# A change to a kernel

A Trainium2 kernel in Tile. Each change is traced through the code before it is run; then its result is given, and at the end why.

## The inputs

From the reference program:

~~~python
kernel_name = 'mk_conv_seq_d4_conv_nhwc128_d1afa3'
~~~

The reference program's inputs, by name, type and shape:

~~~text
x: float32 [4, 64, 64, 128]
L0_conv_qkv_w: float32 [128, 384]
L0_conv_qkv_b: float32 [384]
L0_conv_proj_w: float32 [128, 128]
L0_conv_proj_b: float32 [128]
L0_conv_rpb: float32 [4, 13, 13]
L0_conv_g1_w: float32 [128, 64]
L0_conv_g1_b: float32 [64]
L0_conv_g2_w: float32 [64, 1]
L0_conv_g2_b: float32 [1]
L1_conv_gn_scale: float32 [128]
L1_conv_gn_bias: float32 [128]
L1_conv_wq: float32 [128, 128]
L1_conv_bq: float32 [128]
L1_conv_wk: float32 [128, 128]
L1_conv_bk: float32 [128]
L1_conv_wv: float32 [128, 128]
L1_conv_bv: float32 [128]
L1_conv_wo: float32 [128, 128]
L1_conv_bo: float32 [128]
L2_conv_W_left: float32 [128, 128]
L2_conv_b_left: float32 [128]
L2_conv_W_right: float32 [128, 128]
L2_conv_b_right: float32 [128]
L2_conv_W_gate: float32 [128, 128]
L2_conv_b_gate: float32 [128]
L2_conv_W_eq: float32 [128, 128]
L2_conv_b_eq: float32 [128]
L2_conv_W_out: float32 [128, 128]
L2_conv_b_out: float32 [128]
L2_conv_ln_scale: float32 [128]
L2_conv_ln_bias: float32 [128]
L3_conv_Win: float32 [128, 512]
L3_conv_conv_w: float32 [256, 1, 3, 3]
L3_conv_conv_b: float32 [256]
L3_conv_Wxproj: float32 [256, 10]
L3_conv_dt_weight: float32 [4, 256, 8]
L3_conv_A_log: float32 [1024, 1]
L3_conv_D_param: float32 [1024]
L3_conv_dt_bias: float32 [1024]
L3_conv_gamma: float32 [256]
L3_conv_beta: float32 [256]
L3_conv_Wout: float32 [256, 128]
~~~

## The kernel

This version passes the check below. Parts that the changes do not touch are left out, as marked.

~~~python
from contextlib import ExitStack
import concourse.bass as bass
import concourse.tile as tile
from concourse import mybir
from concourse.masks import make_identity
from concourse._compat import with_exitstack
F32 = mybir.dt.float32
AF = mybir.ActivationFunctionType
ALU = mybir.AluOpType
AX = mybir.AxisListType
PSUM = bass.MemoryType.PSUM
DRAM = bass.MemoryType.DRAM
P = 128
B, H, W, C = 4, 64, 64, 128
L = H * W
NT = L // P
BR, BC = 8, 16
CH = 512
NCH = L // CH
HEADS, HD, KS = 4, 32, 7
NEG = -1.0e30
GH = 64
DI = 256
RANK = 8
NDBL = RANK + 2
MA = {}
MB = {}
COL = {}
ROW = {}
def _layout(into, parts):
    at = 0
    for name, n in parts:
        into[name] = (at, at + n)
        at += n
    return at
NMA = _layout(MA, [("qkv", 384), ("proj", 128), ("g1", GH), ("wq", 128), ("wk", 128), ("right", 128), ("gate", 128),
                   ("out", 128), ("group", 128), ("wv", 128), ("wo", 128), ("left", 128), ("eq", 128), ("cmask", 64)])
NMB = _layout(MB, [("win", 512), ("wout", 256), ("wx", 2 * NDBL)])
NCOL = _layout(COL, [("bq0", 1), ("bk0", 1), ("g1b", 1), ("g2w", 1), ("gn_s", 1), ("gn_b", 1), ("bq", 1), ("bk", 1),
                     ("b_left", 1), ("b_right", 1), ("b_gate", 1), ("b_eq", 1), ("ln_s", 1), ("ln_b", 1),
                     ("conv_b", 2), ("a_log", 8), ("d", 8), ("dt_b", 8), ("gamma", 2), ("beta", 2)])
NROW = _layout(ROW, [("bv0", 128), ("proj_b", 128), ("b_out", 128), ("g2b", 1), ("bv", 128), ("bo", 128)])
RC = CH // W
SC = 2 * CH
class Early:
    pass
def region(n, dy, dx):
    return max(0, -dy - RC * n), min(RC, H - dy - RC * n), max(0, -dx), min(W, W - dx)
@with_exitstack
def conv_seq(ctx, tc, x, mata, matb, cols, rows, rpb, dtw, convw, sel, out):
# ... lines 51 to 53 left out
    dram = ctx.enter_context(tc.tile_pool(name="dram", bufs=1, space=DRAM))
    const = ctx.enter_context(tc.tile_pool(name="const", bufs=1))
    x3_d = [dram.tile([P, L], F32, name=f"x3_d{b}") for b in range(B)]
    def stored(name):
        return [[dram.tile([P, L], F32, name=f"{name}{b}_{f}") for f in range(2)] for b in range(B)]
    ub_d, zf_d = stored("ub_d"), stored("zf_d")
    dbl_d = [dram.tile([NDBL, L], F32, name=f"dbl_d{b}") for b in range(B)]
    ct_d = [dram.tile([1, L], F32, name=f"ct_d{b}") for b in range(B)]
    gw_d, bw_d = dram.tile([P, 2, C], F32, name="gw_d"), dram.tile([P, C], F32, name="bw_d")
    y_d = [
        [
            [[dram.tile([P, SC], F32, name=f"y{t}_{b}{f}{n}") for n in range(L // SC)] for f in range(2)]
# ... lines 66 to 69 left out
    ident = const.tile([P, P], F32, name="ident")
    make_identity(nc, ident)
    col = const.tile([P, NCOL], F32, name="col")
    nc.sync.dma_start(col, cols)
    def cl(name, i=0, n=1, p=P):
        a = COL[name][0] + i
        return col[0:p, a:a + n]
    dt = const.tile([P, DI], F32, name="dt")
    nc.sync.dma_start(dt, dtw)
    na = const.tile([P, 2 * B], F32, name="na")
    nc.scalar.activation(na, cl("a_log", n=2 * B), AF.Exp)
    nc.vector.tensor_scalar(na, na, -1.0, None, ALU.mult)
    big = ctx.enter_context(tc.tile_pool(name="big", bufs=1))
    def ring(shape, name):
        return big.tile(shape, F32, name=name, tag="ring", bufs=5)
# ... lines 85 to 90 left out
):
    nc = tc.nc
    wp = ctx.enter_context(tc.tile_pool(name="wa", bufs=1))
    tmp = ctx.enter_context(tc.tile_pool(name="tmp", bufs=2))
    sml = ctx.enter_context(tc.tile_pool(name="sml", bufs=3))
    psp = ctx.enter_context(tc.tile_pool(name="psA", bufs=1, space=PSUM))
    def ps_s(shape, name):
        return psp.tile(shape, F32, name=name, tag="s", bufs=4)
    def ps_t(shape, name):
        return psp.tile(shape, F32, name=name, tag="t", bufs=2)
    def ps_o(shape, name):
        return psp.tile(shape, F32, name=name, tag="o", bufs=2)
    nma, nrow = MA["wv"][0], ROW["bv"][0]
    ma = wp.tile([P, nma], F32, name="ma")
    nc.sync.dma_start(ma, mata[:, 0:nma])
    row = wp.tile([P, nrow], F32, name="row")
# ... lines 107 to 110 left out
    def m(name, p=P):
        a, e = MA[name]
        return ma[0:p, a:e] if e <= nma else once[0:p, a - nma:e - nma]
    def rw(name, tiles=None):
        a, e = ROW[name]
        r = row[:, a:e] if e <= nrow else once[:, NMA - nma + a - nrow:NMA - nma + e - nrow]
        return r if tiles is None else r.unsqueeze(1).to_broadcast([P, tiles, r.shape[-1]])
    def load_x(b, xt=None, tiles=(0, NT)):
        if xt is None:
            xt = ring([P, NT, C], f"x_{b}")
        src = xf[b].rearrange("(r w) c -> r w c", w=W)
        for j in range(*tiles):
            r, c = BR * (j // 4), BC * (j % 4)
            nc.sync.dma_start(xt[:, j, :], src[r:r + BR, c:c + BC, :])
        return xt
    x_next = load_x(0, tiles=(0, 8))
    cols_of = (19, 22, 19)
    t_d = [dram.tile([BC, HEADS, 2 * KS - 1, n], F32, name=f"t_d{k}") for k, n in enumerate(cols_of)]
    queues = [nc.sync, nc.gpsimd]
    def dma(dst, src):
        queues.reverse()
        return queues[0].dma_start(dst, src)
    neg = tmp.tile([4 * BC, (2 * KS - 1) * 22], F32, name="neg", tag="c512", bufs=9)
# ... lines 134 to 148 left out
    win = wp.tile([P, 2 * DI], F32, name="win")
    nc.sync.dma_start(win, matb[:, MB["win"][0]:MB["win"][1]])
    wx = wp.tile([P, 2, HD], F32, name="wx")
    nc.gpsimd.memset(wx, 0.0)
    cc = wp.tile([P, 2, 9], F32, name="cc0")
# ... lines 154 to 157 left out
    kept_row = wp.tile([P, 2, W], F32, name="kept_row")
    w_le = wp.tile([P, P], F32, name="w_le")
    nc.vector.tensor_tensor(w_le, m("left"), m("eq"), ALU.add)
    b_le = wp.tile([P, 1], F32, name="b_le")
    nc.vector.tensor_tensor(b_le, cl("b_left"), cl("b_eq"), ALU.add)
    b_rs = wp.tile([P, 1], F32, name="b_rs")
    nc.vector.tensor_scalar(b_rs, cl("b_right"), float(W), None, ALU.mult)
    ng2b = wp.tile([P, 1], F32, name="ng2b")
    nc.vector.tensor_scalar(ng2b, rw("g2b"), -1.0, None, ALU.mult)
    sbq0 = wp.tile([P, 1], F32, name="sbq0")
    nc.vector.tensor_scalar(sbq0, cl("bq0"), HD ** -0.5, None, ALU.mult)
    ones = wp.tile([P, P], F32, name="ones")
    nc.vector.memset(ones, 1.0)
    wv_t = tmp.tile([P, P], F32, name="wv_t", tag="c512", bufs=9)
    wvo = wp.tile([P, P], F32, name="wvo")
    vrow = wp.tile([P, C], F32, name="vrow")
    bqk = wp.tile([P, 2], F32, name="bqk")
    spread = tmp.tile([P, 2, P], F32, name="spread", tag="c512", bufs=9)
# ... lines 176 to 193 left out
    def transpose_tiles(src, j0, dst, evac):
        pt = ps_t([P, 4, P], "pt")
        for k in range(4):
            nc.tensor.transpose(pt[:, k, :], src[:, j0 + k, :], ident)
        evac(dst, pt.rearrange("p k t -> p (k t)"))
    def reach(at, n, size):
        first = min(max(at - KS // 2, 0), size - KS)
        return first, min(max(at + n - 1 - KS // 2, 0), size - KS) + KS - first
    def edge(at, n, size):
        return 0 if at == 0 else 2 if at + n == size else 1
    def in_blocks(t, n=4):
        return t.rearrange("p (r b c) -> p r b c", b=n, c=BC)
    v_d = [dram.tile([L, C], F32, name=f"v_d{b}") for b in range(B)]
    edge_d = {}
    def fill_bias(dst, rv, cv, at):
        nk, d = cols_of[cv], dst.rearrange("p (h k) -> p h k", h=HEADS)
        src = t_d[cv].rearrange("q h d k -> q h (d k)")
        first = reach(at, BR, H)[0]
        for qr in range(BR):
            start = reach(at + qr, 1, H)[0]
            to, fr = start - first, start - (at + qr) + KS - 1
            dma(d[BC * qr:BC * qr + BC, :, to * nk:(to + KS) * nk], src[:, :, fr * nk:(fr + KS) * nk])
    def edge_bias(rv):
        t = wp.tile([P, HEADS * 11 * 60], F32, name="be", tag="be")
        if rv in edge_d:
            nc.sync.dma_start(t, edge_d[rv])
        else:
# ... lines 221 to 226 left out
            edge_d[rv] = dram.tile([P, HEADS * 11 * 60], F32, name=f"edge_d{rv}")
            nc.sync.dma_start(edge_d[rv], t)
        return t
    def bias_tiles():
        return [wp.tile([P, HEADS * 14 * n], F32, name=f"bias_m{k}", tag=f"bm{k}") for k, n in enumerate(cols_of)]
    bias_m = bias_tiles()
    bias_d = [dram.tile([P, HEADS * 14 * n], F32, name=f"bias_d{k}") for k, n in enumerate(cols_of)]
# ... lines 234 to 241 left out
    def layer_0(b, xt, edge_t):
        qT = big.tile([P, NT, P], F32, name=f"qT0_{b}", tag="qT")
        kT = big.tile([P, H, W], F32, name=f"kT0_{b}", tag="kT")
        vs = big.tile([P, 30, C], F32, name=f"v0_{b}", tag="v")
        hT = ring([P, L], f"hT_{b}")
        st = sml.tile([P, NCH, 6], F32, name="st1", tag="st1", bufs=1)
        gate = sml.tile([P, NT], F32, name="gate", tag="gate", bufs=2)
        q0, k0, v0 = (MA["qkv"][0] + C * k for k in range(3))
        def pin(ins):
            return tc.keep_in_program_order(ins)
        part_of = {}
        def take_in(n, part):
# ... lines 254 to 257 left out
            if part == 0:
# ... lines 259 to 261 left out
                x = part_of[n] = tmp.tile([P, CH], F32, name="xT", tag="xT", bufs=4)
# ... lines 263 to 276 left out
            elif part == 2:
# ... lines 278 to 281 left out
                vt = tmp.tile([P, 4, C], F32, name="vt", tag="c512", bufs=9)
                pin(nc.vector.tensor_tensor(vt, pv, rw("bv0", 4), ALU.add))
                nc.sync.dma_start(v_d[b][CH * n:CH * n + CH, :].rearrange("(k p) c -> p k c", p=P), vt)
            else:
# ... lines 286 to 288 left out
                g1 = tmp.tile([GH, 4, P], F32, name="g1", tag="g1")
# ... lines 290 to 293 left out
        def gate_of(n):
            g1 = part_of.pop(n)
            pg2 = ps_o([P, 4], "pg2")
            for k in range(4):
                pin(nc.tensor.matmul(pg2[:, k:k + 1], lhsT=g1[:, k, :], rhs=cl("g2w", p=GH), start=True, stop=True))
            g = gate[:, 4 * n:4 * n + 4]
            pin(nc.scalar.activation(g, pg2, AF.Exp, bias=ng2b, scale=-1.0))
            pin(nc.vector.tensor_scalar(g, g, 1.0, None, ALU.add))
            pin(nc.vector.reciprocal(g, g))
        def hand_on(n):
            pt = ps_t([P, 4, P], "pt")
            for k in range(4):
                pin(nc.tensor.transpose(pt[:, k, :], xt[:, 4 * n + k, :], ident))
            h = hT[:, bass.ts(n, CH)]
            pin(nc.scalar.copy(h, pt.rearrange("p k t -> p (k t)")))
            pin(nc.vector.bn_stats(st[:, n, :], h))
        def bias_in(i):
            gb = tmp.tile([P, C], F32, name="gb", tag="gb")
            nc.gpsimd.tensor_scalar(gb, rw("proj_b"), gate[:, i:i + 1], 1.0, ALU.mult, ALU.mult)
            nc.gpsimd.tensor_tensor(xt[:, i, :], xt[:, i, :], gb, ALU.add)
        trios, blocks, edges = {}, {}, {0: edge_t}
        def score(i):
# ... lines 316 to 338 left out
            mx = sml.tile([P, HEADS], F32, name="mx0", tag="mx0", bufs=4)
# ... lines 340 to 354 left out
        def soften(i, heads):
            k = blocks[i]
            if heads[0] == 0:
                k.sm = sml.tile([P, HEADS], F32, name="sm0", tag="sm0", bufs=4)
            for h in heads:
                pin(nc.scalar.activation(
                    k.pr[:, h], k.pr[:, h], AF.Exp, bias=k.mx[:, h:h + 1], accum_out=k.sm[:, h:h + 1]
                ))
        def normalise(i):
            k = blocks[i]
            pin(nc.vector.reciprocal(k.sm, k.sm))
            for h in range(HEADS):
                nc.gpsimd.tensor_scalar(k.pr[:, h], k.pr[:, h], k.sm[:, h:h + 1], 1.0, ALU.mult, ALU.mult)
            k.prT = []
        def by_key(i, g, evac):
            k = blocks[i]
            if g < len(k.tiles):
                at, n, _ = k.tiles[g]
                pt = ps_t([P, HEADS, P], "pt0")
                for h in range(HEADS):
                    pin(nc.tensor.transpose(pt[0:n, h, :], k.pr[:, h, at:at + n], ident))
                prT = tmp.tile([P, HEADS, P], F32, name="prT0", tag="c512", bufs=9)
                pin(evac(prT[0:n], pt[0:n]))
                k.prT.append(prT)
        def value(i):
            k = blocks[i]
            po = ps_o([P, P], "po0")
            for g, (at, n, slot) in enumerate(k.tiles):
                for h in range(HEADS):
                    hp = slice(HD * h, HD * h + HD)
                    pin(nc.tensor.matmul(
                        po[hp, :], lhsT=vs[0:n, slot, hp], rhs=k.prT[g][0:n, h, :],
                        start=(g == 0), stop=(g == len(k.tiles) - 1),
                    ))
            k.oT = tmp.tile([P, P], F32, name="oT0", tag="oT")
            pin(nc.scalar.copy(k.oT, po))
        def project(i):
            k = blocks.pop(i)
            pp = ps_o([P, C], "pp0")
            pin(nc.tensor.matmul(pp, lhsT=k.oT, rhs=m("proj"), start=True, stop=True))
            pin(nc.vector.scalar_tensor_tensor(xt[:, i, :], pp, gate[:, i:i + 1], xt[:, i, :], ALU.mult, ALU.add))
# ... lines 396 to 423 left out
    def layer_1(b, xt, hT, st, between):
        mv = sml.tile([P, 2], F32, name="mv1", tag="mv1", bufs=1)
# ... lines 426 to 428 left out
        gm = sml.tile([P, 1], F32, name="gm", tag="gm", bufs=1)
        nc.vector.tensor_copy(gm, pm)
        dv = sml.tile([P, 1], F32, name="dv", tag="dv", bufs=1)
        nc.vector.tensor_tensor(dv, mv[:, 0:1], gm, ALU.subtract)
        vv = sml.tile([P, 1], F32, name="vv", tag="vv", bufs=1)
# ... lines 434 to 436 left out
        sd = sml.tile([P, 1], F32, name="sd", tag="sd", bufs=1)
        nc.vector.tensor_scalar(sd, pvar, 1e-6, None, ALU.add)
        nc.scalar.activation(sd, sd, AF.Sqrt)
        ga = sml.tile([P, 1], F32, name="ga", tag="ga", bufs=1)
        nc.vector.reciprocal(ga, sd)
        nc.vector.tensor_tensor(ga, ga, cl("gn_s"), ALU.mult)
        qT = big.tile([P, L], F32, name=f"qT1_{b}", tag="qT")
        kT = big.tile([P, L], F32, name=f"kT1_{b}", tag="kT")
        v = big.tile([P, NT, C + 1], F32, name=f"v1_{b}", tag="v")
# ... lines 446 to 461 left out
        G = 4
        class Block:
            pass
        def start(i):
            k = Block()
            k.st = ring([P, NT, P], "st")
            k.mx = tmp.tile([P, 2 * G, P], F32, name="mx1", tag="mx1")
            return k
        def score(i, k, g):
            ps = ps_s([P, G, P], "sc1")
            for r in range(G):
                nc.tensor.matmul(
                    ps[:, r, :], lhsT=kT[:, bass.ts(G * g + r, P)], rhs=qT[:, bass.ts(i, P)], start=True, stop=True
                )
            nc.scalar.copy(k.st[:, G * g:G * g + G, :], ps)
            if g == 3:
                nc.vector.tensor_tensor(k.mx, k.st[:, 0:8, :], k.st[:, 8:16, :], ALU.max)
            elif g in (5, 7):
                nc.vector.tensor_tensor(k.mx, k.mx, k.st[:, 4 * g - 4:4 * g + 4, :], ALU.max)
        def fold(k):
            mx = k.mx
            for n in (4, 2, 1):
                nc.vector.tensor_tensor(mx[:, 0:n, :], mx[:, 0:n, :], mx[:, n:2 * n, :], ALU.max)
        def soften(k):
# ... lines 486 to 488 left out
            nm = sml.tile([P, 1], F32, name="nm1", tag="nm1")
            nc.vector.tensor_reduce(nm, pt, AX.X, ALU.max, negate=True)
            dm = tmp.tile([P, P], F32, name="dm1", tag="dm1")
# ... lines 492 to 498 left out
        def value(k, g):
            if g == 0:
                k.po = ps_o([P, C + 1], "po1")
            for j in range(G * g, G * g + G):
                nc.tensor.matmul(k.po, lhsT=k.st[:, j, :], rhs=v[:, j, :], start=(j == 0), stop=(j == NT - 1))
        def finish(i, k):
            ri = sml.tile([P, 1], F32, name="ri1", tag="ri1")
            nc.vector.reciprocal(ri, k.po[:, C:C + 1])
            nc.vector.scalar_tensor_tensor(xt[:, i, :], k.po[:, 0:C], ri, xt[:, i, :], ALU.mult, ALU.add)
        blocks = {}
        for i in range(NT + 2):
# ... lines 510 to 522 left out
            between(i)
    def by_block(t, order):
        return t.rearrange("p (b r c) -> p " + order, b=4, c=BC)
    eps = wp.tile([P, 1], F32, name="eps2")
    nc.vector.memset(eps, 1e-5)
    fresh = {}
    def layer_2(b, xt):
        kept = {}
        def turn(n):
            xT = tmp.tile([P, CH], F32, name="x2T", tag="c512", bufs=9)
            transpose_tiles(xt, 4 * n, xT, nc.scalar.copy)
            rs = sml.tile([P, CH // W], F32, name="rs", tag="rs")
            nc.vector.tensor_reduce(rs, by_block(xT, "r b c"), AX.XY, ALU.add)
            kept[n] = xT, rs
        def mix(n):
# ... lines 538 to 540 left out
            rt = sml.tile([P, CH // W], F32, name="rt", tag="rt")
            nc.vector.tensor_scalar(rt, pr, b_rs, None, ALU.add)
            pg = ps_s([P, CH], "pg2")
            nc.tensor.matmul(pg, lhsT=m("gate"), rhs=xT, start=True, stop=True)
            sg = tmp.tile([P, CH], F32, name="sg", tag="c512", bufs=9)
# ... lines 546 to 548 left out
            o1 = tmp.tile([P, CH], F32, name="o1", tag="c512", bufs=9)
# ... lines 550 to 556 left out
        def add(n):
# ... lines 558 to 563 left out
            mv = sml.tile([P, 4, 2], F32, name="mv2", tag="mv2")
            for k in range(4):
                st = sml.tile([P, 6], F32, name="st2", tag="st2")
                nc.vector.bn_stats(st, xt[:, 4 * n + k, :])
                nc.vector.bn_aggr(mv[:, k, :], st)
            rd = sml.tile([P, 4], F32, name="rd2", tag="rd2")
# ... lines 570 to 572 left out
        def norm(n):
# ... lines 574 to 578 left out
            if stays:
                x3 = fresh[n] = tmp.tile([P, CH], F32, name="x3k", tag="g1")
            else:
                x3 = tmp.tile([P, CH], F32, name="x3", tag="c512", bufs=9)
# ... lines 583 to 591 left out
    def by_image_rows(t):
        return t.rearrange("p (i j) -> p i j", j=W)
    def front(b):
        xh = wp.tile([P, 2, 2, RC + 2, W], F32, name="xh", tag="be")
        accs = [wp.tile([P, 2, CH], F32, name=f"acc{k}", tag=f"bm{2 * k}") for k in range(2)]
        u0 = wp.tile([P, 2, CH], F32, name="u0", tag="bm1")
        x_of, parts_of, sums, u_of = {}, [], {}, {}
        def at_end(i, n):
            return i == B - 1 and n >= 4
        def by_product(i, n):
            return n == 3 or at_end(i, n)
        def load(i, n):
            if at_end(i, n):
                x_of[i, n] = fresh.pop(n)
                return
            x = x_of[i, n] = tmp.tile([P, CH], F32, name="xc", tag="g1")
            nc.sync.dma_start(x, x3_d[i][:, bass.ts(n, CH)])
        def project(i, n):
            me = n & 1
            for f in range(2):
                pi = ps_s([P, CH], "pi")
                nc.tensor.matmul(pi, lhsT=win[:, P * f:P * f + P], rhs=x_of[i, n], start=True, stop=True)
                nc.scalar.copy(xh[:, me, f, 1:RC + 1, :], by_image_rows(pi))
            if n == 4 and i < b:
                nc.gpsimd.tensor_copy(xh[:, me, :, 0, :], kept_row)
            elif n > 0:
                nc.gpsimd.tensor_copy(xh[:, me, :, 0, :], xh[:, 1 - me, :, RC, :])
                nc.gpsimd.tensor_copy(xh[:, 1 - me, :, RC + 1, :], xh[:, me, :, 1, :])
        def project_row(i, n):
            me = n & 1
            x = tmp.tile([P, W], F32, name="xr", tag="oT")
            nc.sync.dma_start(x, x3_d[i][:, CH * n:CH * n + W])
            pi = ps_t([P, 2, W], "pr3")
            for f in range(2):
                nc.tensor.matmul(pi[:, f, :], lhsT=win[:, P * f:P * f + P], rhs=x, start=True, stop=True)
            nc.scalar.copy(xh[:, 1 - me, :, RC + 1, :], pi)
            nc.gpsimd.tensor_copy(kept_row, xh[:, 1 - me, :, RC, :])
        def silu(i, n, to, of):
            ins = nc.scalar.activation(to, of, AF.Silu)
            if not at_end(i, n):
                tc.keep_in_program_order(ins)
        def gate(i, n):
            x = x_of.pop((i, n))
            for f in range(2):
                pz = ps_s([P, CH], "pz")
                nc.tensor.matmul(pz, lhsT=win[:, DI + P * f:DI + P * f + P], rhs=x, start=True, stop=True)
                zf = tmp.tile([P, CH], F32, name="zf", tag="c512", bufs=9)
                silu(i, n, zf, pz)
                nc.sync.dma_start(zf_d[i][f][:, bass.ts(n, CH)], zf)
        def tap(n, f, dy, dx):
            r0, r1, c0, c1 = region(n, dy, dx)
            t = 3 * (dy + 1) + dx + 1
            acc = by_image_rows(accs[n & 1][:, f, :])[:, r0:r1, c0:c1]
            return acc, xh[:, n & 1, f, 1 + r0 + dy:1 + r1 + dy, c0 + dx:c1 + dx], cc[:, f, t:t + 1]
        def begin(n, f):
            acc, x, c = tap(n, f, 0, 0)
            nc.scalar.activation(acc, x, AF.Identity, bias=cl("conv_b", f), scale=c)
        def taps(i, n):
            v = (1, 0) if n < NCH - 1 else (-1, 0)
            gp, ve = [v, (-1, 1), (1, -1), (1, 1)], [(-v[0], 0), (0, -1), (0, 1), (-1, -1)]
            return (gp[:2], ve + gp[2:]) if (i, n) == (B - 1, NCH - 1) else (gp, ve)
        def multiply(i, n, f, which):
            for k in which:
                dy, dx = taps(i, n)[0][k]
                acc, x, c = tap(n, f, dy, dx)
                if k == 0:
                    sums[n, f] = tmp.tile([P, CH], F32, name="gsum", tag="c512", bufs=9)
                    nc.scalar.activation(by_image_rows(sums[n, f]), x, AF.Copy, scale=c)
                else:
                    p = tmp.tile([P, CH], F32, name="tp", tag="xT", bufs=4)
                    p = by_image_rows(p)[:, 0:acc.shape[1], 0:acc.shape[2]]
                    nc.scalar.activation(p, x, AF.Copy, scale=c)
                    parts_of.append((i, n, f, k, p))
        def add_parts():
            for i, n, f, k, p in parts_of:
                of = taps(i, n)[0]
                r0, r1, c0, c1 = region(n, *of[k])
                a = by_image_rows(sums[n, f])[:, r0:r1, c0:c1]
                nc.gpsimd.tensor_tensor(a, a, p, ALU.add)
                if k == len(of) - 1:
                    acc = accs[n & 1][:, f, :]
                    nc.gpsimd.tensor_tensor(acc, acc, sums.pop((n, f)), ALU.add)
            parts_of.clear()
        def add_taps(i, n, f):
            for dy, dx in taps(i, n)[1]:
                acc, x, c = tap(n, f, dy, dx)
                nc.vector.scalar_tensor_tensor(acc, x, c, acc, ALU.mult, ALU.add)
        def diagonals():
            dg = x_of["dg"] = ring([P, 2, 9, P], "dg")
            for f in range(2):
                for t in range(9):
                    nc.gpsimd.tensor_scalar(dg[:, f, t, :], ident, cc[:, f, t:t + 1], None, ALU.mult)
        def convolve_by_pe(i, n, f):
            ps = ps_o([P, CH], "pc3")
            sums.setdefault(n, []).append(ps)
            order = [(0, 0)] + [(dy, dx) for dy in (-1, 0, 1) for dx in (-1, 0, 1) if (dy, dx) != (0, 0)]
            for k, (dy, dx) in enumerate(order):
                r0, r1, c0, c1 = region(n, dy, dx)
                nc.tensor.matmul(
                    by_image_rows(ps)[:, r0:r1, c0:c1], lhsT=x_of["dg"][:, f, 3 * (dy + 1) + dx + 1, :],
                    rhs=xh[:, n & 1, f, 1 + r0 + dy:1 + r1 + dy, c0 + dx:c1 + dx], start=(k == 0), stop=(k == 8),
                )
        def activate(i, n, apart=False):
            if apart:
                u_of[i, n] = [tmp.tile([P, CH], F32, name="u1", tag="c512", bufs=9) for _ in range(2)]
                for f in range(2):
                    if (i, n) in ((B - 1, 5), (B - 1, 6)):
                        nc.scalar.activation(u_of[i, n][f], sums[n][f], AF.Silu, bias=cl("conv_b", f))
                    else:
                        silu(i, n, u_of[i, n][f], accs[n & 1][:, f, :])
            else:
                u_of[i, n] = [u0[:, f, :] for f in range(2)]
                silu(i, n, u0, accs[n & 1])
        def sum_of(i, n, f, b):
            at = L - CH * (n + 1) if i & 1 else CH * n
            return y_d[(i ^ b) >> 1][b][f][at // SC][:, at % SC:at % SC + CH]
        def load_du(i, n):
            for f in range(2):
                z = x_of[i, n, "z", f] = tmp.tile([P, CH], F32, name="du", tag="c512", bufs=9)
                nc.sync.dma_start(z, sum_of(i, n, f, i - 1))
        def lower(i, n):
            lo, hi = CH * n, CH * n + CH
            u = u_of[i, n]
            pd = ps_t([P, P], "pd")
            for f in range(2):
                for g in range(4):
                    nc.tensor.matmul(
                        pd[HD * g:HD * g + HD, :], lhsT=wx[:, f, :], rhs=u[f][:, bass.ts(g, P)],
                        start=(f == 0), stop=(f == 1),
                    )
            dq = tmp.tile([P, P], F32, name="dq", tag="gb")
            nc.scalar.copy(dq, pd)
            for g in range(4):
                nc.sync.dma_start(dbl_d[i][:, lo + P * g:lo + P * g + P], dq[HD * g:HD * g + NDBL, :])
            if by_product(i, n):
                pb = ps_s([P, CH], "pb3")
                for g in range(4):
                    r = HD * g + RANK
                    nc.tensor.matmul(
                        pb[:, bass.ts(g, P)], lhsT=ident[:, r:r + 1].to_broadcast([P, P]), rhs=dq, start=True, stop=True
                    )
            else:
                bb = x_of[i, n, "b"] = tmp.tile([P, CH], F32, name="bb0", tag="c512", bufs=9)
                nc.sync.dma_start(bb, dbl_d[i][RANK:RANK + 1, lo:hi][0].partition_broadcast(P))
            for f in range(2):
                if i & 1:
                    du = x_of.pop((i, n, "z", f))
                    nc.vector.scalar_tensor_tensor(du, u[f][:, ::-1], cl("d", 2 * i + f), du, ALU.mult, ALU.add)
                    for b2 in range(B):
                        nc.sync.dma_start(sum_of(i, n, f, b2), du)
                else:
                    du = tmp.tile([P, CH], F32, name="du", tag="c512", bufs=9)
                    nc.scalar.activation(du, u[f], AF.Copy, scale=cl("d", 2 * i + f))
                    nc.sync.dma_start(sum_of(i, n, f, i), du)
            if by_product(i, n):
                times_b(i, n, pb, nc.vector)
        def times_b(i, n, bb, engine):
            for f, u in enumerate(u_of.pop((i, n))):
                engine.tensor_tensor(u, u, bb, ALU.mult)
                nc.sync.dma_start(ub_d[i][f][:, bass.ts(n, CH)], u)
        def turn_c(i, part):
            if part == 0:
                ct = x_of["c"] = tmp.tile([W, 2, W], F32, name="ct", tag="gb")
                nc.sync.dma_start(ct[:, 0, :], by_image_rows(dbl_d[i][RANK + 1:RANK + 2, :])[0])
            else:
                ct = x_of.pop("c")
                pt = ps_t([W, W], "pt3")
                nc.tensor.transpose(pt, ct[:, 0, :], ident[0:W, 0:W])
                nc.scalar.copy(ct[:, 1, :], pt)
                nc.sync.dma_start(by_image_rows(ct_d[i])[0], ct[:, 1, :])
        def output_weights():
            a = MB["wout"][0]
            wo, gw, bb, bw = (tmp.tile([P, 2, C], F32, name=k, tag="c512", bufs=9) for k in ("wo3", "gw0", "bb3", "bw0"))
# ... lines 765 to 779 left out
        whole = [(b - 1, 4 + j) for j in range(4)] if b > 0 else [None] * 4
# ... lines 781 to 783 left out
        u_at = [4 * k + 7 for k in range(6)] + [30, 32 + (b == B - 1)]
        def convolve(i, n, fs, half):
            for f in fs:
                if half == 0:
                    begin(n, f)
                multiply(i, n, f, range(len(taps(i, n)[0]))[2 * half:2 * half + 2])
            for f in fs if half else []:
                add_taps(i, n, f)
        def end(i):
            c = B - 1
            for n, at in ((5, 30), (6, 34), (7, 38)):
                if i == at:
                    load(c, n)
                    project(c, n)
                if i == at + (4 if n == 6 else 1):
                    gate(c, n)
            if i in (30, 31):
                convolve(c, 4, range(2), i - 30)
            if i in (35, 36):
                convolve_by_pe(c, 5, i - 35)
            if i == 38:
                convolve_by_pe(c, 6, 0)
                convolve_by_pe(c, 6, 1)
            if i == 38:
                convolve(c, 7, range(2), 0)
                convolve(c, 7, range(2), 1)
            for n, at in ((4, 35), (5, 37), (6, 39), (7, 39)):
                if i == at - 1:
                    load_du(c, n)
                if i == at:
                    activate(c, n, True)
                if i == at + 1:
                    lower(c, n)
            if i == NT:
                early.ub = big.tile([P, L], F32, name="ub_0", tag="qT")
                early.dbl, early.cb = ring([P, L], "dbl"), ring([P, L], "cb_0")
                for k in range(2):
                    nc.sync.dma_start(early.dbl[32 * k:32 * k + NDBL, :], dbl_d[k])
                for g in range(2):
                    nc.sync.dma_start(early.ub[:, bass.ts(g, L // 2)], ub_d[0][0][:, bass.ts(g, L // 2)])
                nc.sync.dma_start(early.cb, dbl_d[0][RANK + 1:RANK + 2, :][0].partition_broadcast(P))
        def turn(i):
# ... lines 826 to 832 left out
            if j < 8:
# ... lines 834 to 838 left out
                if now and j < 7:
                    convolve(*now, (r // 2,), r & 1)
                elif now and r < 2:
                    convolve(*now, range(2), r)
                if r == 3:
                    for c in takes[j]:
                        gate(*c)
                    for c in takes[j + 1] if j < 7 else []:
                        load(*c)
            for c, at in zip(whole, u_at):
                if c and i == at - 1 and c[0] & 1:
                    load_du(*c)
                if c and i == at:
                    activate(*c, at >= 32)
                if c and i == at + 1:
                    lower(*c)
                if c and i == at + 2 and not by_product(*c):
                    times_b(*c, x_of.pop((*c, "b")), nc.gpsimd)
            if b > 0 and i in (22, 24):
                turn_c(b - 1, (i - 22) // 2)
            if b == 0 and i == 3:
# ... lines 860 to 871 left out
        for _ in coming:
            pass
        parts = layer_2(b, xt)
# ... lines 875 to 898 left out
def layer_3(ctx, tc, of, dt, na, ident, cl, big, early, x3_d, ub_d, zf_d, y_d, dbl_d, ct_d, gw_d, bw_d):
    nc = tc.nc
    def pool(name, bufs=1, **kw):
        return tc.tile_pool(name=name, bufs=bufs, reuse_waits="tile", **kw)
    wp = ctx.enter_context(pool("wb"))
    gw = wp.tile([P, 2, C], F32, name="gw")
    bw = wp.tile([P, C], F32, name="bw")
    eps = wp.tile([P, 1], F32, name="eps")
    ct = wp.tile([W, 2, W], F32, name="ct")
    def place(name, tag, bufs=1):
        return big.tile([P, L], F32, name=name, tag=tag, bufs=bufs)
    dbl, ub_s, cb_s = early.dbl, [early.ub, wp.tile([P, L], F32, name="ub_1")], [early.cb, place("cb_1", "v")]
# ... lines 911 to 913 left out
    def by_rows(t):
        return t.rearrange("p (i j) -> p i j", j=W)
    def turn_c(b, pt):
        nc.tensor.transpose(pt, ct[:, 0, :], ident[0:W, 0:W])
        nc.scalar.copy(ct[:, 1, :], pt)
        nc.sync.dma_start(by_rows(bc_d[b][2])[0], ct[:, 1, :])
    def load_ub(f, k):
        for g in range(2):
            half = bass.ts(g, L // 2)
            nc.sync.dma_start(ub_s[f][:, half], ub_d[k][f][:, half])
    def load_c(k, t):
        nc.sync.dma_start(cb_s[t], bc_d[k][1 + t][0].partition_broadcast(P))
    def turned(t):
        return t.rearrange("p (i j) -> p j i", j=W)
    def at(t, order, lo, hi):
        t = t[:, ::-1] if order & 1 else t
        t = turned(t) if order & 2 else t.rearrange("p (i j) -> p i j", j=W)
        return t[:, lo // W:hi // W, :]
    for b in range(2, B):
        nc.sync.dma_start(dbl[32 * b:32 * b + NDBL, :], dbl_d[b])
    NSC = L // SC
    with pool("s", 2) as sp, pool("psC", 2, space=PSUM) as psp:
        todo = []
        for k in range(B):
            one, two = k & 1, 1 - (k & 1)
            for part, f in enumerate((one, two, two, one)):
# ... lines 940 to 946 left out
                for at_n in range(NSC):
                    n = NSC - 1 - at_n if k & 1 else at_n
                    todo.append((loads, [(f, k, 2 * (part >> 1) + q, n) for q in range(2)]))
                    loads = []
        def act(ins):
            return tc.keep_in_program_order(ins)
        def deltas(pair):
            pdt = [psp.tile([P, 2, CH], F32, name=f"pdt{j}", tag=f"dt{j}", bufs=1) for j in range(2)]
            for g in range(2):
                for j, (f, k, b, n) in enumerate(pair):
                    o, g0 = 32 * b, SC * n + CH * g
                    nc.tensor.matmul(
                        pdt[j][:, g, :], lhsT=dt[o:o + RANK, P * f:P * f + P],
                        rhs=at(dbl[o:o + RANK, :], k & 2, g0, g0 + CH), start=True, stop=True,
                    )
            parts = []
            for j, (f, k, b, n) in enumerate(pair):
                de = sp.tile([P, SC], F32, name="de", tag="de", bufs=4)
                act(nc.scalar.activation(
                    de, pdt[j].rearrange("p g t -> p (g t)"), AF.Softplus, bias=cl("dt_b", 2 * k + f)
                ))
                inp = sp.tile([P, SC], F32, name="inp", tag="inp", bufs=4)
                nc.gpsimd.tensor_tensor(
                    by_rows(inp), by_rows(de), at(ub_s[f], b ^ (k & 1), SC * n, SC * n + SC), ALU.mult
                )
                parts.append((de, inp))
            return parts
        def decay(step, de):
            f, k = step[0:2]
            h = psp.tile([P, SC], F32, name="h", tag="h")
            act(nc.scalar.activation(h, de, AF.Exp, scale=na[:, 2 * k + f:2 * k + f + 1]))
            return h
        ends, late = {}, []
        def back(f, k, b, n, inp, h):
            order = b ^ (k & 1)
            lo, hi = SC * n, SC * (n + 1)
            first, last = (NSC - 1, 0) if k & 1 else (0, NSC - 1)
            way = slice(None, None, -1) if k & 1 else slice(None)
            prev = 0.0 if n == first else ends[b]
            nc.vector.tensor_tensor_scan(h[:, way], h[:, way], inp[:, way], prev, ALU.mult, ALU.add)
            if n != last:
                ends[b] = sp.tile([P, 1], F32, name="end", tag="end", bufs=4)
# ... lines 989 to 993 left out
            there, here = y_d[k >> 1][b][f][m], ys[b][:, SC * m:SC * m + SC]
            if f == 1 and k == 2:
                nc.vector.tensor_tensor(here[:, flip], h, c, ALU.mult)
                late.append((here, there))
            else:
                yo = sp.tile([P, SC], F32, name="yo", tag="yo", bufs=6)
                nc.vector.tensor_tensor(yo[:, flip], h, c, ALU.mult)
                nc.gpsimd.dma_start(here if f == 1 and k == 3 else there, yo, accum_op=ALU.add)
        parts = deltas(todo[0][1])
        for j, ((loads, pair), after) in enumerate(zip(todo, todo[1:] + [None])):
            for load, *args in loads:
                load(*args)
            coming = deltas(after[1]) if after else None
            hs = [decay(step, de) for step, (de, _) in zip(pair, parts)]
            if late and todo[j][1][0][0:2] != (1, 2):
                nc.gpsimd.dma_start(*late.pop(0), accum_op=ALU.add)
            for step, (_, inp), h in zip(pair, parts, hs):
                back(*step, inp, h)
            if j == 0:
                nc.sync.dma_start(gw, gw_d)
                nc.sync.dma_start(bw, bw_d)
                nc.sync.dma_start(ct[:, 0, :], by_rows(bc_d[B - 1][1])[0])
            if j == 18:
                turn_c(B - 1, psp.tile([P, 2, CH], F32, name="pt3", tag="dt0", bufs=1)[0:W, 0, 0:W])
            parts = coming
        assert not late
    with pool("o", 2) as op, pool("psD", 2, space=PSUM) as psp:
        def pin(ins):
            return tc.keep_in_program_order(ins)
        yts = [cb_s[0], ub_s[0], cb_s[1], ub_s[1]]
        gm = op.tile([P, 2, C + 1], F32, name="gm3", tag="gm3", bufs=1)
# ... lines 1025 to 1030 left out
        def load_turned(b):
            for m in range(NSC):
                pin(nc.sync.dma_start(yts[b][:, bass.ts(m, SC)], y_d[1][b][0][m]))
        def load(j):
            b, n = chunks[j]
            c = held[j] = Chunk()
            c.yl = op.tile([P, 2, CH], F32, name="yl", tag="yl", bufs=4)
            c.zc = op.tile([P, 2, CH], F32, name="zc", tag="zc", bufs=4)
            lo = L - CH * (n + 1) if b & 1 else CH * n
            for f in range(2):
                pin(nc.sync.dma_start(c.yl[:, f, :], y_d[0][b][f][lo // SC][:, lo % SC:lo % SC + CH]))
                pin(nc.sync.dma_start(c.zc[:, f, :], zf_d[b][f][:, bass.ts(n, CH)]))
        def add_turned(j):
            b, n = chunks[j]
            c = held[j]
            c.yc = op.tile([P, 2, CH], F32, name="yc", tag="yc", bufs=3)
            c.sum = None
            for f, yt in enumerate((yts[b], ys[b])):
                yn = c.yl[:, f, ::-1] if b & 1 else c.yl[:, f, :]
                yr = at(yt, 2 | b & 1, CH * n, CH * n + CH)
                if f == 0 and j % 4 == 2:
                    back_t = op.tile([P, CH], F32, name="back", tag="back", bufs=1)
# ... lines 1053 to 1056 left out
        def times_gate(j):
            c = held[j]
            if c.sum is None:
                pin(nc.vector.tensor_tensor(c.yc, c.yc, c.zc, ALU.mult))
            else:
                ps = psp.tile([P, CH], F32, name="ysum", tag="s", bufs=1)
                for i, part in enumerate(c.sum):
                    pin(nc.tensor.matmul(ps, lhsT=ident, rhs=part, start=(i == 0), stop=(i == 1)))
                pin(nc.vector.tensor_tensor(c.yc[:, 0, :], ps, c.zc[:, 0, :], ALU.mult))
                pin(nc.vector.tensor_tensor(c.yc[:, 1, :], c.yc[:, 1, :], c.zc[:, 1, :], ALU.mult))
        def project(j, p):
            c = held[j]
            if p == 0:
                c.po = []
                c.var = op.tile([P, 4, 2], F32, name="var3", tag="var3", bufs=3)
            py = psp.tile([P, 2, DI], F32, name="py", tag="y", bufs=3)
            po = psp.tile([P, 2, C + 1], F32, name="po3", tag="o", bufs=4)
            for q in range(2):
                ts = bass.ts(2 * p + q, P)
                for f in range(2):
                    pin(nc.tensor.transpose(py[:, q, P * f:P * f + P], c.yc[:, f, ts], ident))
            for q in range(2):
                ts = bass.ts(2 * p + q, P)
                for f in range(2):
                    pin(nc.tensor.matmul(po[:, q, :], lhsT=c.yc[:, f, ts], rhs=gm[:, f, :], start=(f == 0), stop=(f == 1)))
            st = op.tile([P, 6], F32, name="st3", tag="st3", bufs=3)
            pin(nc.vector.bn_stats(st, py[:, 0, :]))
            pin(nc.vector.bn_aggr(c.var[:, 2 * p, :], st))
            nm = op.tile([P, 1], F32, name="nm3", tag="nm3", bufs=3)
            pin(nc.scalar.activation(nm, po[:, 1, C:C + 1], AF.Copy, scale=-1.0 / 16))
            sq = op.tile([P, DI], F32, name="sq3", tag="sq3", bufs=2)
            pin(nc.scalar.activation(
                sq, py[:, 1, :], AF.Square, bias=nm, scale=1.0 / 16, accum_out=c.var[:, 2 * p + 1, 1:2]
            ))
            c.po.append(po)
        def root(j):
            c = held[j]
            c.rd = op.tile([P, 4], F32, name="rd3", tag="rd3", bufs=3)
            pin(nc.scalar.activation(c.rd, c.var[:, :, 1], AF.Sqrt, bias=eps))
        def give_out(j, p):
            b, n = chunks[j]
            c = held[j]
            if p == 0:
                pin(nc.vector.reciprocal(c.rd, c.rd))
                c.ot = op.tile([P, 4, C], F32, name="ot", tag="ot", bufs=3)
# ... lines 1102 to 1131 left out
def packed(v):
    import numpy as np
    def put(n, parts, where):
        a = np.zeros((P, n), np.float32)
        for name, value in parts.items():
            value = value.reshape(value.shape[0], -1)
            a[0:value.shape[0], where[name][0]:where[name][1]] = value
        return a
    def halves(a):
        return a.reshape(-1, P).T
# ... lines 1142 to 1182 left out
def kernel(**inputs):
# ... lines 1184 to 1188 left out
    args = {
        k: nc.dram_tensor(f"in_{k}", a.shape, mybir.dt.from_np(a.dtype), kind="ExternalInput").ap()
        for k, a in arrays.items()
    }
    out = nc.dram_tensor("out", (B, H, W, C), F32, kind="ExternalOutput").ap()
# ... lines 1194 to 1198 left out
~~~

## The check

Each version is built for the chip and then run in the instruction-level simulator with its race detector on. The run must end, and the outputs must be finite and agree with the reference within bounds. A version can fail by a data race, a semaphore race, a deadlock, NaN or inf, wrong values, a read of memory that it has not written, or a refusal by the build. The simulator fills memory that was never written with NaN and refuses most reads of bytes that still belong to an earlier tile. Tile gives a tile its slot at its first write; tiles of one tag take their slots in the order in which the code first writes them, while other ready work may be reordered; a deadlock over slots is found when the kernel is built.

## Change 1, to the kernel above

~~~diff
--- before.py
+++ after.py
@@ -612,11 +612,12 @@
                 pi = ps_s([P, CH], "pi")
                 nc.tensor.matmul(pi, lhsT=win[:, P * f:P * f + P], rhs=x_of[i, n], start=True, stop=True)
                 nc.scalar.copy(xh[:, me, f, 1:RC + 1, :], by_image_rows(pi))
+            row = nc.vector if at_end(i, n) and n > 5 else nc.gpsimd
             if n == 4 and i < b:
                 nc.gpsimd.tensor_copy(xh[:, me, :, 0, :], kept_row)
             elif n > 0:
-                nc.gpsimd.tensor_copy(xh[:, me, :, 0, :], xh[:, 1 - me, :, RC, :])
-                nc.gpsimd.tensor_copy(xh[:, 1 - me, :, RC + 1, :], xh[:, me, :, 1, :])
+                row.tensor_copy(xh[:, me, :, 0, :], xh[:, 1 - me, :, RC, :])
+                row.tensor_copy(xh[:, 1 - me, :, RC + 1, :], xh[:, me, :, 1, :])
         def project_row(i, n):
             me = n & 1
             x = tmp.tile([P, W], F32, name="xr", tag="oT")
@@ -649,7 +650,7 @@
         def taps(i, n):
             v = (1, 0) if n < NCH - 1 else (-1, 0)
             gp, ve = [v, (-1, 1), (1, -1), (1, 1)], [(-v[0], 0), (0, -1), (0, 1), (-1, -1)]
-            return (gp[:2], ve + gp[2:]) if (i, n) == (B - 1, NCH - 1) else (gp, ve)
+            return (gp[:2], ve + gp[2:]) if i == B - 1 and n in (5, 7) else (gp, ve)
         def multiply(i, n, f, which):
             for k in which:
                 dy, dx = taps(i, n)[0][k]
@@ -681,22 +682,29 @@
             for f in range(2):
                 for t in range(9):
                     nc.gpsimd.tensor_scalar(dg[:, f, t, :], ident, cc[:, f, t:t + 1], None, ALU.mult)
-        def convolve_by_pe(i, n, f):
-            ps = ps_o([P, CH], "pc3")
-            sums.setdefault(n, []).append(ps)
-            order = [(0, 0)] + [(dy, dx) for dy in (-1, 0, 1) for dx in (-1, 0, 1) if (dy, dx) != (0, 0)]
+        def convolve_by_pe(i, n, f, part=None):
+            if part != 1:
+                sums[n, f] = ps_o([P, CH], "pc3")
+            ps = sums[n, f]
+            order = [(dy, dx) for dy in (-1, 0, 1) for dx in (-1, 0, 1) if (dy, dx) != (0, 0)]
+            order = order[5:] if part == 1 else [(0, 0)] + order
             for k, (dy, dx) in enumerate(order):
                 r0, r1, c0, c1 = region(n, dy, dx)
-                nc.tensor.matmul(
+                if dy == 1 and part is not None:
+                    r0, r1 = (RC - 1, RC) if part else (0, RC - 1)
+                ins = nc.tensor.matmul(
                     by_image_rows(ps)[:, r0:r1, c0:c1], lhsT=x_of["dg"][:, f, 3 * (dy + 1) + dx + 1, :],
-                    rhs=xh[:, n & 1, f, 1 + r0 + dy:1 + r1 + dy, c0 + dx:c1 + dx], start=(k == 0), stop=(k == 8),
+                    rhs=xh[:, n & 1, f, 1 + r0 + dy:1 + r1 + dy, c0 + dx:c1 + dx], start=(k == 0 and part != 1),
+                    stop=(k == len(order) - 1 and part != 0),
                 )
+                if k == 0:
+                    tc.keep_in_program_order(ins)
         def activate(i, n, apart=False):
             if apart:
                 u_of[i, n] = [tmp.tile([P, CH], F32, name="u1", tag="c512", bufs=9) for _ in range(2)]
                 for f in range(2):
-                    if (i, n) in ((B - 1, 5), (B - 1, 6)):
-                        nc.scalar.activation(u_of[i, n][f], sums[n][f], AF.Silu, bias=cl("conv_b", f))
+                    if i == B - 1 and (n, f) in ((6, 0), (6, 1), (7, 0)):
+                        nc.scalar.activation(u_of[i, n][f], sums.pop((n, f)), AF.Silu, bias=cl("conv_b", f))
                     else:
                         silu(i, n, u_of[i, n][f], accs[n & 1][:, f, :])
             else:
@@ -705,10 +713,12 @@
         def sum_of(i, n, f, b):
             at = L - CH * (n + 1) if i & 1 else CH * n
             return y_d[(i ^ b) >> 1][b][f][at // SC][:, at % SC:at % SC + CH]
-        def load_du(i, n):
+        def copy_du(i, n):
+            m = (L - CH * (n + 2)) // SC
             for f in range(2):
-                z = x_of[i, n, "z", f] = tmp.tile([P, CH], F32, name="du", tag="c512", bufs=9)
-                nc.sync.dma_start(z, sum_of(i, n, f, i - 1))
+                for b2 in range(B):
+                    if b2 != i - 1:
+                        nc.sync.dma_start(y_d[(i ^ b2) >> 1][b2][f][m], y_d[(i ^ (i - 1)) >> 1][i - 1][f][m])
         def lower(i, n):
             lo, hi = CH * n, CH * n + CH
             u = u_of[i, n]
@@ -734,14 +744,11 @@
                 bb = x_of[i, n, "b"] = tmp.tile([P, CH], F32, name="bb0", tag="c512", bufs=9)
                 nc.sync.dma_start(bb, dbl_d[i][RANK:RANK + 1, lo:hi][0].partition_broadcast(P))
             for f in range(2):
+                du = tmp.tile([P, CH], F32, name="du", tag="c512", bufs=9)
+                nc.scalar.activation(du[:, ::-1] if i & 1 else du, u[f], AF.Copy, scale=cl("d", 2 * i + f))
                 if i & 1:
-                    du = x_of.pop((i, n, "z", f))
-                    nc.vector.scalar_tensor_tensor(du, u[f][:, ::-1], cl("d", 2 * i + f), du, ALU.mult, ALU.add)
-                    for b2 in range(B):
-                        nc.sync.dma_start(sum_of(i, n, f, b2), du)
+                    nc.gpsimd.dma_start(sum_of(i, n, f, i - 1), du, accum_op=ALU.add)
                 else:
-                    du = tmp.tile([P, CH], F32, name="du", tag="c512", bufs=9)
-                    nc.scalar.activation(du, u[f], AF.Copy, scale=cl("d", 2 * i + f))
                     nc.sync.dma_start(sum_of(i, n, f, i), du)
             if by_product(i, n):
                 times_b(i, n, pb, nc.vector)
@@ -791,29 +798,41 @@
                 add_taps(i, n, f)
         def end(i):
             c = B - 1
-            for n, at in ((5, 30), (6, 34), (7, 38)):
-                if i == at:
-                    load(c, n)
-                    project(c, n)
-                if i == at + (4 if n == 6 else 1):
-                    gate(c, n)
+            if i in (30, 34, 38):
+                n = i // 4 - 2
+                load(c, n)
+                project(c, n)
+            if i == 31:
+                gate(c, 5)
             if i in (30, 31):
                 convolve(c, 4, range(2), i - 30)
+            if i == 34:
+                convolve(c, 5, range(2), 0)
+                convolve(c, 5, range(2), 1)
+                activate(c, 4, True)
             if i in (35, 36):
-                convolve_by_pe(c, 5, i - 35)
+                convolve_by_pe(c, 6, i - 35, 0)
+            if i == 36:
+                lower(c, 4)
+                activate(c, 5, True)
+            if i == 37:
+                lower(c, 5)
+                gate(c, 6)
             if i == 38:
-                convolve_by_pe(c, 6, 0)
-                convolve_by_pe(c, 6, 1)
-            if i == 38:
-                convolve(c, 7, range(2), 0)
-                convolve(c, 7, range(2), 1)
-            for n, at in ((4, 35), (5, 37), (6, 39), (7, 39)):
-                if i == at - 1:
-                    load_du(c, n)
-                if i == at:
-                    activate(c, n, True)
-                if i == at + 1:
-                    lower(c, n)
+                convolve(c, 7, (1,), 0)
+                convolve(c, 7, (1,), 1)
+                for f in range(2):
+                    convolve_by_pe(c, 6, f, 1)
+                activate(c, 6, True)
+                convolve_by_pe(c, 7, 0)
+                lower(c, 6)
+                gate(c, 7)
+            if i == 39:
+                activate(c, 7, True)
+            if i == 40:
+                lower(c, 7)
+                for n in (2, 4, 6):
+                    copy_du(c, n)
             if i == NT:
                 early.ub = big.tile([P, L], F32, name="ub_0", tag="qT")
                 early.dbl, early.cb = ring([P, L], "dbl"), ring([P, L], "cb_0")
@@ -845,9 +864,12 @@
                         gate(*c)
                     for c in takes[j + 1] if j < 7 else []:
                         load(*c)
+            for k, at in ((0, 16), (2, 28), (4, 32)):
+                if i == at and whole[k] and whole[k][0] & 1:
+                    copy_du(*whole[k])
+            if b > 0 and i == 8 and (b - 1) & 1:
+                copy_du(b - 1, 2)
             for c, at in zip(whole, u_at):
-                if c and i == at - 1 and c[0] & 1:
-                    load_du(*c)
                 if c and i == at:
                     activate(*c, at >= 32)
                 if c and i == at + 1:
@@ -971,9 +993,11 @@
                 )
                 parts.append((de, inp))
             return parts
-        def decay(step, de):
+        def states():
+            return psp.tile([P, SC], F32, name="h", tag="h")
+        def decay(step, de, h=None):
             f, k = step[0:2]
-            h = psp.tile([P, SC], F32, name="h", tag="h")
+            h = states() if h is None else h
             act(nc.scalar.activation(h, de, AF.Exp, scale=na[:, 2 * k + f:2 * k + f + 1]))
             return h
         ends, late = {}, []
@@ -999,12 +1023,15 @@
                 yo = sp.tile([P, SC], F32, name="yo", tag="yo", bufs=6)
                 nc.vector.tensor_tensor(yo[:, flip], h, c, ALU.mult)
                 nc.gpsimd.dma_start(here if f == 1 and k == 3 else there, yo, accum_op=ALU.add)
+        hs = [states() for _ in range(2)]
         parts = deltas(todo[0][1])
+        hs = [decay(step, de, h) for step, (de, _), h in zip(todo[0][1], parts, hs)]
         for j, ((loads, pair), after) in enumerate(zip(todo, todo[1:] + [None])):
             for load, *args in loads:
                 load(*args)
             coming = deltas(after[1]) if after else None
-            hs = [decay(step, de) for step, (de, _) in zip(pair, parts)]
+            if j > 0:
+                hs = [decay(step, de) for step, (de, _) in zip(pair, parts)]
             if late and todo[j][1][0][0:2] != (1, 2):
                 nc.gpsimd.dma_start(*late.pop(0), accum_op=ALU.add)
             for step, (_, inp), h in zip(pair, parts, hs):
~~~

### Trace

1. The diff, hunk by hunk.
- `project`: the two halo-row copies in `xh` move to VectorE for image 3, n = 6, 7.
- `taps`: the short GpSimd list now applies to (3,5) and (3,7).
- `convolve_by_pe`: gains `part`; the PSUM tile (tag "o", 2 slots) is kept in `sums[n, f]`; `start`/`stop` change; the first matmul is pinned.
- `activate`: reads PSUM for (6,0), (6,1), (7,0) of image 3.
- `load_du` is replaced by `copy_du`, DRAM to DRAM between `y_d` tiles.
- `lower`: `du` (tag "c512") is written by ScalarE, reversed for odd i, and added into `sum_of(i, n, f, i - 1)` by a GpSimd DMA.
- `end`: new schedule for turns 30 to 40.
- `turn`: `copy_du` at turns 8, 16, 28, 32; `load_du` is gone.
- `layer_3`: `states()`, tag "h"; the first `decay` pair moves ahead of the loop.

2. Halo copies on VectorE. Both operands are fp32 SBUF from partition 0, which is legal. Source and destination are different halves of one tile and do not overlap. Tile tracks the accesses to `xh`.

3. Is chunk 5 complete before its half of `xh` is reused? Chunk 5 sits in half 1. `project(c, 6)` at turn 34 writes its row 9, and `convolve(c, 5, ...)` follows in the same turn. `project(c, 7)` overwrites half 1 only at turn 38. With the short list, half 0 runs `begin` and k = 0, 1; `range(2)[2:4]` is empty in half 1, which runs six VectorE taps. Centre + 2 + 6 = 9 taps. Tap k = 0 is (1,0), region rows 0 to `min(8, 64-1-40)` = 8, so `gsum` is written whole. The GpSimd sums wait for `add_parts`, whose call is in the left-out head of `turn` and is not guessed at. `activate(c, 5)` comes two turns later, at 36. `activate(c, 4)` at 34 comes three turns after its second half at 31.

4. Split accumulation for chunk 6 (RC = 8). Part 0, turns 35 and 36: nine matmuls, `start` on k = 0 only, which covers all 512 columns, one bank. For dy = 1 the rows are 0 to 7, reading `xh` rows 2 to 8; row 9 is not yet written and is not read. Part 1, turn 38: `order[5:]` of the eight off-centre taps is (1,-1), (1,0), (1,1), output row 7, reading `xh` row 9, written by `project(c, 7)` earlier in that turn. No `start`. The Trainium skill, "PSUM — Partial Sum Buffer", states that such a matmul adds where the bit is set; the k = 0 matmul set all columns, and no other tile uses that bank meanwhile. Each output row receives nine taps, less the borders.

5. Tag "o", two slots. (6,0) takes one at 35 and (6,1) the other at 36; both are held until `activate(c, 6)` at 38. A third "o" tile first written in between would have to wait. In the printed `front` code between 35 and 38, `lower` uses "t" and "s", `gate` and `project` use "s". `convolve_by_pe(c, 7, 0)` comes after `activate(c, 6)` and waits for a release that does not depend on it. `mix`, `add` and `norm` are partly left out, and whether they take "o" then is not printed. The pinned k = 0 matmuls run in the order (6,0,0), (6,1,0), (6,0,1), (6,1,1), (7,0), and each needs only earlier work.

6. Chunk 7. f = 1 goes through `convolve` into `accs[1][:, 1]`, last read by `activate(c, 5)` at 36. Tap k = 0 is (-1,0), rows 0 to 8, whole. `add_parts` pops `sums[7, 1]`. f = 0 goes by TensorE with `part=None`: dy = 1 gives r1 = `min(8, 64-1-56)` = 7, so row 9 is not read. `activate(c, 7)` at 39 pops `sums[7, 0]` and reads `accs[1][:, 1]`, one turn after the convolution, as before the change. Keys (6,f) and (7,0) are never set by `multiply`.

7. `lower`, odd i. `sum_of(1, n, f, 0)` is `y_d[0][0]`; `sum_of(3, n, f, 2)` is `y_d[0][2]`. Who writes them first? Image 0 writes `sum_of(0, n, f, 0)` = `y_d[0][0]` and image 2 writes `y_d[0][2]`, plain DMAs, all eight chunks. Odd chunk n lands at `L - CH*(n+1)`, the place of even chunk 7 − n: n = 0 at 3584, n = 3 at 2048, n = 7 at 0. The removed `load_du` read those same addresses one turn earlier, so the even write precedes. The Trainium skill, "DMA: Bandwidth & Descriptors", allows accumulation only from GpSimd and warns that an accumulate beside another access loses data; the queue is GpSimd and the DRAM tile is tracked by Tile. Writing `du[:, ::-1]` from `u` equals reading `u[:, ::-1]`; a negative step on a ScalarE output is printed nowhere else, and the Trainium skill does not say more than that later dims are element steps.

8. `copy_du` targets. i = 1: source `y_d[0][0]`; b2 = 1, 2, 3 give `y_d[0][1]`, `y_d[1][2]`, `y_d[1][3]`. i = 3: source `y_d[0][2]`; b2 = 0, 1, 3 give `y_d[1][0]`, `y_d[1][1]`, `y_d[0][3]`. These are the tiles the old loop over b2 wrote. `m = (4096 - 512(n+2)) // 1024`: n = 0 → 3, n = 2 → 2, n = 4 → 1, n = 6 → 0, each block holding odd chunks n and n + 1.

9. Are all four blocks copied? For image 1, calls fall in `front(2)`: turn 8 gives n = 2 (m = 2), turn 16 `whole[0]` = (1,4) (m = 1), turn 28 `whole[2]` = (1,6) (m = 0). Turn 32 uses `whole[4]`, which is extended in left-out lines; `u_at` has eight entries and `whole[k]` may be None for k < 4, which points to four further entries. Whether `whole[4]` is (b, 0) is not printed; with (b, 0) it gives m = 3 in `front(1)` and `front(3)`. For image 3, turn 40 gives n = 2, 4, 6.

10. Is each block finished when copied? `u_at` = 7, 11, 15, 19, 23, 27, 30, 32 or 33; `lower` runs at +1. (1,4) at 8 and (1,5) at 12 precede 16. (1,6) at 16 and (1,7) at 20 precede 28. `whole[4]` at 24 and `whole[5]` at 28 precede 32. `whole[6]` at 31 and `whole[7]` at 33 precede turn 8 of the next front, provided that turn 33 runs; for image 3, 31 and 34 precede 40. In `end`, `lower` runs at 36, 37, 38, 40, and `copy_du` follows `lower(c, 7)`.

11. Tag "c512", nine slots, turn 38. `gsum`, two `u1` for chunk 6, `bb0`, two `du`, two `zf`. The prefetched `du` tiles are gone and the new ones are freed by their own DMA. `times_b(..., pb, nc.vector)` frees `u1` inside `lower`, since `by_product` holds for `at_end`. No printed holder waits on a later writer.

12. `layer_3`. Two "h" tiles of 2 banks each plus `dt0`, `dt1` of 2 banks each make 8 banks, unchanged. `states()` twice before `deltas` takes no slot until `decay` writes. The first `deltas` reads `ub_s[f]` and `dbl` before the loop as it did already; `decay` reads only `de` and `na`. At j = 0 `back` uses these `hs`; at j = 1 new tiles wait for their release.

13. Weighing. No printed line gives a certain fault. Possible ones, ranked: a slot deadlock on "o" or "c512" from left-out code in turns 35 to 38; a refusal of the reversed ScalarE output or of the split accumulation; a missing block m = 3. The riskiest new access is the part-1 matmul, closed by `start=(k == 0 and part != 1)` and the row-9 write in `project(c, 7)`. The forecast is a pass.

Verdict before the run: it passes the check (chance of passing: 66 in 100).

### Result

The version passed the check. It also gave the right result on a Trainium2 chip.

## Why change 1 passed

A near version produced NaN or inf:

~~~text
NonfiniteError: y1_312_152 has 131072 nan elements, 100%
~~~

From that version to this one:

~~~diff
--- before.py
+++ after.py
@@ -868,4 +868,6 @@
                 if i == at and whole[k] and whole[k][0] & 1:
                     copy_du(*whole[k])
+            if b > 0 and i == 8 and (b - 1) & 1:
+                copy_du(b - 1, 2)
             for c, at in zip(whole, u_at):
                 if c and i == at:
@@ -996,5 +998,5 @@
         def decay(step, de, h=None):
             f, k = step[0:2]
-            h = h or states()
+            h = states() if h is None else h
             act(nc.scalar.activation(h, de, AF.Exp, scale=na[:, 2 * k + f:2 * k + f + 1]))
             return h
~~~

The weakest place is the fan-out of the `du` sums. The old `lower` wrote every `sum_of(i, n, f, b2)` itself. Now an odd image adds only into the tile of `i - 1`, and the other three tiles are filled by `copy_du`, one block `m` per call. The rule comes from the code: each odd image needs calls with n = 0, 2, 4, 6 (m = 3, 2, 1, 0), each after `lower` of chunks n and n + 1.

For image 1, the loop over `((0, 16), (2, 28), (4, 32))` gives n = 4, 6 and, likely, 0 (`whole[4]` is not printed). Among the printed calls, n = 2 comes only from `copy_du(b - 1, 2)` at `i == 8`. Image 3 gets it from `for n in (2, 4, 6)` in `end`.

The near version lacks that line; its other difference, `h or states()`, touches no `y_d` tile. `y1_312` is `y_d[1][3][1][2]`: i = 1, b2 = 3 gives `(1 ^ 3) >> 1` = 1, and `(4096 - 2048) // 1024` = 2. The count 128 × 1024 = 131072 is the whole tile, never written, so NaN. The message names no reader; likely it is the `late` DMA for `f == 1 and k == 2`, with `there` as source. The near version on a chip: not run.

The trace in hindsight. Steps 8 to 10 decided it: they tied turn 8 to n = 2, m = 2.

False steps:
- Step 4, "row 9 is not yet written": `project(c, 5)` wrote row 9 of half 0 at turn 30, for chunk 4; it is stale until turn 38, not unwritten.
- Step 6, "never set by `multiply`": `multiply` sets `sums[6, f]` and `sums[7, 0]` for images 0 to 2; true only for image 3.
- Step 7, "one turn earlier": `load_du` ran at `at - 1` and `lower` at `at + 1`, two turns.
- Step 11 lists `bb0` at turn 38: `by_product` holds for (3,6), so `pb3` in PSUM is used instead.

Steps 3, 5, 9 and 10 rested on left-out lines (`add_parts` call, tag "o" users, `whole[4]`, turn 33). The pass settles them; the chip run settles the reversed ScalarE output and the split accumulation.

To carry over. When a write to several DRAM tiles inside a chunk loop is replaced by separate block copies placed at fixed turns, list every (image, block) pair against the call that copies it, and check that the call follows the last add into that block.
